# A change to a kernel

A Trainium2 kernel in raw Bass for eight cores. Each change is traced through the code before it is run; then its result is given, and at the end why.

## The inputs

From the reference program:

~~~python
kernel_name = 'mk_macaron_d1_jaxref_4096_d1529a'
def setup_inputs(seed: int = 0):
    np.random.seed(seed)
    _w = jnp.asarray
    def _L0_attn_setup():
        import jax, jax.numpy as jnp
        import numpy as np
        BH = 32
        BW = 32
        key = jax.random.key(seed)
        k1, k2, k3, k4 = jax.random.split(key, 4)
        B, S, K, N = (2, 2048, 4096, 4096)
        data = jax.random.normal(k1, (B, S, K), dtype=jnp.float32)
        weight = jax.random.normal(k2, (N, K), dtype=jnp.float32) * 0.02
        bias = jax.random.normal(k3, (N,), dtype=jnp.float32) * 0.02
        Nb, Kb = (N // BH, K // BW)
        block_on = jax.random.uniform(k4, (Nb, Kb)) < 0.3
        mask = jnp.repeat(jnp.repeat(block_on, BH, axis=0), BW, axis=1).astype(jnp.int32)
        return {'data': data, 'mask': mask, 'weight': weight, 'bias': bias}
    _L0_attn_in = _L0_attn_setup()
    def _L0_ffn_setup():
        import jax, jax.numpy as jnp
        import numpy as np
        O, G, GS = (4096, 32, 128)
        I = G * GS
        B, S = (2, 2048)
        key = jax.random.key(seed)
        k1, k2, k3, k4, k5 = jax.random.split(key, 5)
        x = jax.random.normal(k1, (B, S, I), dtype=jnp.float32)
        qweight = jax.random.randint(k2, (O, G, GS), 0, 16, dtype=jnp.int32)
        scales = jax.random.uniform(k3, (O, G, 1), dtype=jnp.float32) * 0.05 + 0.001
        scaled_zeros = jax.random.normal(k4, (O, G, 1), dtype=jnp.float32) * 0.05
        bias = jax.random.normal(k5, (O,), dtype=jnp.float32) * 0.02
        return {'x': x, 'qweight': qweight, 'scales': scales, 'scaled_zeros': scaled_zeros, 'bias': bias}
    _L0_ffn_in = _L0_ffn_setup()
    _d = {
        "L0_attn_data": _L0_attn_in["data"],
        "L0_attn_mask": _L0_attn_in["mask"],
        "L0_attn_weight": _L0_attn_in["weight"],
        "L0_attn_bias": _L0_attn_in["bias"],
        "L0_ffn_qweight": _L0_ffn_in["qweight"],
        "L0_ffn_scales": _L0_ffn_in["scales"],
        "L0_ffn_scaled_zeros": _L0_ffn_in["scaled_zeros"],
        "L0_ffn_bias": _L0_ffn_in["bias"],
    }
    _x0 = _d["L0_attn_data"]
    _d["L0_attn_data"] = jax.random.normal(jax.random.fold_in(jax.random.key(seed), 1), (4, 2048, 4096), dtype=_x0.dtype)
    del _x0
    return _d
~~~

## The kernel

This version passes the check below. Lines that stand in the diff are not repeated here, as marked.

~~~python
import ml_dtypes
import numpy as np
from contextlib import ExitStack
import concourse.bass as bass
import concourse.mybir as mybir
from concourse.bass_utils import run_bass_kernel_spmd
F32 = mybir.dt.float32
# ... lines 8 to 14 stand in the diff
D = 4096
TOK = 1024
EPS = 1e-5
NB = 8
NS = 8
NG = 4
# ... lines 21 to 42 stand in the diff
    return before[-1] if before else None
# ... lines 44 to 49 stand in the diff
    qd = nc.dram_tensor("qd", [NS * NG * 4, 128, 1024], I16, kind="ExternalInput").ap()
    wd = nc.dram_tensor("wd", [WTILES, 128, 512], F32, kind="ExternalInput").ap()
    md = nc.dram_tensor("md", [128, 128 * 256], I32, kind="ExternalInput").ap()
    sd = nc.dram_tensor("sd", [32, D], F32, kind="ExternalInput")
    zd = nc.dram_tensor("zd", [32, D], F32, kind="ExternalInput")
    fb = nc.dram_tensor("fb", [1, D], F32, kind="ExternalInput")
    ab = nc.dram_tensor("ab", [1, D], F32, kind="ExternalInput")
    idn = nc.dram_tensor("idn", [128, 128], BF16, kind="ExternalInput").ap()
    y = nc.dram_tensor("y", [TOK, D], F32, kind="ExternalOutput").ap()
    st = ExitStack()
    E = st.enter_context
# ... lines 61 to 67 stand in the diff
    mv = E(nc.sbuf_tensor("mv", [128, 2 * NB], F32))
    istd = E(nc.sbuf_tensor("istd", [128, NB], F32))
# ... lines 70 to 98 stand in the diff
    p_tr = sem("pe_piece_transposed")
    v_prod = sem("v_q_times_scale")
    v_w = sem("v_chunk_dequantized")
    v_wm = sem("v_tile_masked")
    v_ev = sem("v_accumulated")
    v_te = sem("v_piece_copied")
    v_bn = sem("v_bnstats")
    v_agg = sem("v_aggregated")
    v_eps = sem("v_eps")
    v_rcp = sem("v_reciprocal")
    v_neg = sem("v_negmean")
    v_mr = sem("v_mask_summed")
    v_bm = sem("v_blockmask")
    a_istd = sem("a_istd")
# ... lines 113 to 130 stand in the diff
        else:
            eng.wait_ge(p_acc, 7 * (8 * l + s) + t + 1)
    def copied(eng, l, t, k):
# ... lines 134 to 209 stand in the diff
            sc.wait_ge(v_rcp, n)
            sc.activation(istd[:, t:t + 1], mv[:, 2 * t + 1:2 * t + 2], AF.Sqrt).then_inc(a_istd, 1)
            sc.wait_ge(a_istd, n)
            sc.wait_ge(v_neg, n)
# ... lines 214 to 256 stand in the diff
                    copy_transposed(l, t)
                elif t:
# ... lines 259 to 340 stand in the diff
            else:
                v.scalar_tensor_tensor(r, ps[t][:], 0.5, r, ALU.mult, ALU.add).then_inc(v_ev, 1)
        def slab_stats(l, s, t):
            if l:
                v.wait_ge(v_ev, 8 * (8 * (l - 1) + s) + t + 1)
                if s == 0:
                    v.wait_ge(v_agg, 8 * (l - 1) + t + 1)
# ... lines 348 to 437 stand in the diff
                copied(te, l, *tr_before(l, t, k))
            elif l:
# ... lines 440 to 453 stand in the diff
                    copied(te, l, *tr_last(l, t))
            for kk in range(8):
                if t == 0 and kk % 2 == 0:
# ... lines 457 to 464 stand in the diff
                    ins.then_inc(p_acc, 1)
                if tr is not None and kk % 2 == 1:
                    transpose_piece(tr[0], tr[1], kk // 2)
        te.wait_ge(s_id, 16)
        for k in range(4):
# ... lines 470 to 479 stand in the diff
                for t in range(4):
                    block(G, t, (l, t + 2))
                block(G + 1, 0, (l, 6))
                block(G + 1, 1, (l, 7))
                for gg, t0 in ((1, 2), (0, 4), (1, 4)):
                    for t in range(t0, t0 + 2 if t0 == 2 else NB):
# ... lines 486 to 492 stand in the diff
        blk.gpsimd(gpsimd_program)
        blk.vector(vector_program)
        blk.tensor(tensor_program)
    st.close()
    return nc
_CACHE = {}
def _get_nc():
    if "nc" not in _CACHE:
        _CACHE["nc"] = build_nc()
    return _CACHE["nc"]
def kernel(L0_attn_data, L0_attn_mask, L0_attn_weight, L0_attn_bias,
           L0_ffn_qweight, L0_ffn_scales, L0_ffn_scaled_zeros, L0_ffn_bias):
    def by_position(a):
        n = a.shape[0]
        return np.ascontiguousarray(a.reshape(n, 128, 32).transpose(0, 2, 1).reshape(n, D))
    def tiles(w):
        return w.reshape(128, 8, 4, 128, 32).transpose(1, 4, 3, 2, 0).reshape(8, 32, 128, 512)
    x = by_position(np.asarray(L0_attn_data, dtype=np.float32).reshape(8192, D))
    q = tiles(np.asarray(L0_ffn_qweight).reshape(D, D).astype(np.int16))
    qd = np.ascontiguousarray(q.reshape(8, 16, 2, 128, 512).transpose(0, 1, 3, 2, 4).reshape(128, 128, 1024))
    wd = np.ascontiguousarray(tiles(np.asarray(L0_attn_weight, dtype=np.float32)).reshape(256, 128, 512))
    mask = np.asarray(L0_attn_mask).astype(np.int8).reshape(128, 32, 128, 32)
    md = np.ascontiguousarray(mask.transpose(2, 0, 1, 3)).reshape(128, 128 * 1024).view(np.int32)
    sd = by_position(np.asarray(L0_ffn_scales, dtype=np.float32).reshape(D, 32).T)
    zd = by_position(np.asarray(L0_ffn_scaled_zeros, dtype=np.float32).reshape(D, 32).T)
    fb = by_position(np.asarray(L0_ffn_bias, dtype=np.float32).reshape(1, D))
    ab = by_position(np.asarray(L0_attn_bias, dtype=np.float32).reshape(1, D))
    idn = np.eye(128).astype(ml_dtypes.bfloat16)
    common = {"idn": idn, "qd": qd, "wd": wd, "md": md, "sd": sd, "zd": zd, "fb": fb, "ab": ab}
    in_maps = [dict(common, x_in=np.ascontiguousarray(x[TOK * c:TOK * (c + 1)]))
               for c in range(8)]
    nc = _get_nc()
    res = run_bass_kernel_spmd(nc, in_maps, core_ids=list(range(8)))
    out = np.concatenate([np.asarray(res.results[c]["y"]) for c in range(8)], axis=0)
    out = out.reshape(8192, 32, 128).transpose(0, 2, 1).reshape(4, 2048, D)
    return np.ascontiguousarray(out).astype(np.float32)
~~~

## The check

Each version is built for the chip and then run in the instruction-level simulator with its race detector on. The run must end, and the outputs must be finite and agree with the reference within bounds. A version can fail by a data race, a semaphore race, a deadlock, NaN or inf, wrong values, a read of memory that it has not written, or a refusal by the build. The simulator fills memory that was never written with NaN and refuses most reads of bytes that still belong to an earlier tile. The race detector takes semaphore waits and drains, with what follows from them, as order. Queue order serves between TensorE's matmuls and transposes, except in the row-tile case below; on another engine it does not order a compute instruction's write after an earlier compute instruction's read, whatever the distance. It also counts as data races, when nothing orders them, two engines on one PSUM bank and 32-partition quadrant, reads included; two matmuls from different row tiles of one tiling mode into one bank and quadrant; and two Pool instructions in which different Q7 cores both read or both write the same 16 partitions, the cores being counted from each operand's start partition. A wait on an engine's compute instruction covers its earlier compute instructions. Most reads of SBUF or PSUM bytes last written under another tensor's name are refused, padding included.

## Change 1, to the kernel above

~~~diff
--- before.py
+++ after.py
@@ -8,7 +8,6 @@
 BF16 = mybir.dt.bfloat16
 I16 = mybir.dt.int16
 I32 = mybir.dt.int32
-I8 = mybir.dt.int8
 AF = mybir.ActivationFunctionType
 ALU = mybir.AluOpType
 AX = mybir.AxisListType
@@ -21,22 +20,40 @@
 NGRP = 3 * NS * NG
 NMASK = 64
 WTILES = 256
+def ring_slot(G):
+    if G < 3:
+        return G
+    if G < 63:
+        return 2 if G == 31 else (1 - G % 2 if G < 31 else G % 2)
+    return 2 if G == 63 else (1, 0, 2)[(G - 64) % 3]
+def ring_before(G):
+    return max([k for k in range(G) if ring_slot(k) == ring_slot(G)], default=-1)
+DQ_ORDER = ([(G, c) for G in range(30) for c in range(4)] + [(31, 0), (31, 1)]
+            + [(30, c) for c in range(4)] + [(31, 2), (31, 3)]
+            + [(G, c) for G in range(64, NGRP) for c in range(4)])
+DQ_NO = {chunk: n + 1 for n, chunk in enumerate(DQ_ORDER)}
+def q_uses(G, c):
+    return len([1 for k, d in DQ_ORDER[:DQ_NO[G, c]] if d == c and ring_slot(k) == ring_slot(G)])
 def w_slot(i):
-    return i % 3 if i < 16 else (i - 16) % 6
+    return (i - 16) % 6 if 16 <= i < 240 else i % 2
 def w_uses(i):
     return len([k for k in range(i + 1) if w_slot(k) == w_slot(i)])
 def w_before(i):
     return max([k for k in range(i) if w_slot(k) == w_slot(i)], default=-1)
-def by_act(l, k):
-    return k < (2 if l else 1)
+def by_act(l, t, k):
+    return k < 1 if l else t == 7 and k < 2
+def by_pool(l, t, k):
+    return not by_act(l, t, k)
 def copied_by_act(l, t, k):
     return k >= 2 if l else t < 7
+def copied_by_dve(l, t, k):
+    return not copied_by_act(l, t, k)
 def pieces(l, t, k, which):
     return len([1 for n in range(32 * l + 4 * t + k + 1) if which(n // 32, n // 4 % 8, n % 4)])
 def tr_bank(l, t, k):
     if l == 0:
         return 4 + k if t < 4 else t + k % (8 - t)
-    return k + t if t < 2 else 4 + k
+    return k if t < 2 else 4 + k
 def tr_before(l, t, k):
     b = tr_bank(l, t, k)
     before = [(u, m) for u in range(t + 1) for m in range(4) if (u, m) < (t, k) and tr_bank(l, u, m) == b]
@@ -44,6 +61,13 @@
 def tr_last(l, b):
     last = [(u, m) for u in range(8) for m in range(4) if tr_bank(l, u, m) == b]
     return last[-1] if last else None
+def masks_with(G):
+    at = [k for k in range(5, 28) if k % 4]
+    if G not in at:
+        return 0, 0
+    n = at.index(G)
+    first = 4 * n if n < 10 else 40 + 3 * (n - 10)
+    return first, first + (4 if n < 10 else 3)
 def build_nc():
     nc = bass.Bass("TRN2", target_bir_lowering=False, dynamic_dma_scratch_size=256)
     x_in = nc.dram_tensor("x_in", [TOK, D], F32, kind="ExternalInput").ap()
@@ -61,7 +85,7 @@
     R = E(nc.sbuf_tensor("R", [128, NB * D], F32))
     xnT = E(nc.sbuf_tensor("xnT", [128, NB * D], BF16))
     ring = [E(nc.sbuf_tensor(f"ring{i}", [128, 4096], BF16)) for i in range(2)]
-    bias_sb = E(nc.sbuf_tensor("bias_sb", [128, 256], F32))
+    bias_sb = E(nc.sbuf_tensor("bias_sb", [128, 512], BF16))
     stats = E(nc.sbuf_tensor("stats", [128, NB * 48], F32))
     idn_sb = E(nc.sbuf_tensor("idn_sb", [128, 128], BF16))
     bm = E(nc.sbuf_tensor("bm", [128, 128], BF16))
@@ -70,29 +94,28 @@
     nmi = E(nc.sbuf_tensor("nmi", [128, NB], F32))
     stU = ExitStack()
     S4 = stU.enter_context(nc.sbuf_tensor("S4", [128, 512], F32))
-    zf = stU.enter_context(nc.sbuf_tensor("zf", [128, 512], F32))
     Z4 = stU.enter_context(nc.sbuf_tensor("Z4", [128, 512], BF16))
     bmsum = stU.enter_context(nc.sbuf_tensor("bmsum", [128, 128], F32))
     stU.close()
-    wst = [E(nc.sbuf_tensor(f"wst{i}", [128, 512], F32)) for i in range(3)]
-    stX = ExitStack()
-    xnp = [stX.enter_context(nc.sbuf_tensor(f"xnp{i}", [128, 1024], BF16)) for i in range(3)]
-    stX.close()
+    wst = [E(nc.sbuf_tensor(f"wst{i}", [128, 512], F32)) for i in range(2)]
+    stC = ExitStack()
+    ring.append(stC.enter_context(nc.sbuf_tensor("ring2", [128, 4096], BF16)))
+    stC.close()
     stM = ExitStack()
-    mk = [stM.enter_context(nc.sbuf_tensor(f"mk{i}", [128, 512], I32)) for i in range(3)]
+    mk = [stM.enter_context(nc.sbuf_tensor(f"mk{i}", [128, 512], I32)) for i in range(4)]
     stM.close()
-    wst += [E(nc.sbuf_tensor(f"wst{i}", [128, 512], F32)) for i in range(3, 6)]
+    wst += [E(nc.sbuf_tensor(f"wst{i}", [128, 512], F32)) for i in range(2, 6)]
     ps = [E(nc.psum_tensor(f"ps{t}", [128, 512], F32)) for t in range(NB)]
     def sem(name):
         return E(nc.semaphore(name))
+    s_id = sem("idn_in")
     s_x = [[sem(f"x_in{t}_{h}") for h in range(2)] for t in range(NB)]
-    s_q = [[sem(f"q_in{r}_{c}") for c in range(4)] for r in range(2)]
+    s_q = [[sem(f"q_in{r}_{c}") for c in range(4)] for r in range(3)]
     s_S = sem("S_in")
-    s_zf = sem("zf_in")
+    s_Z = sem("Z_in")
     s_b = sem("bias_in")
-    s_m = [sem(f"mask_in{i}") for i in range(3)]
+    s_m = [sem(f"mask_in{i}") for i in range(4)]
     s_wt = [sem(f"wt_in{i}") for i in range(6)]
-    s_id = sem("idn_in")
     s_y = sem("y_out")
     p_acc = sem("pe_slab_of_block")
     p_free = sem("pe_chunk_read")
@@ -113,18 +136,18 @@
     a_nmi = sem("a_nmi")
     a_xn = sem("a_piece")
     a_te = sem("a_piece_copied")
-    a_z = sem("a_zeros")
+    a_pf = sem("a_bias_in_bank")
     g_xn = sem("g_piece")
     g_half = sem("g_bias_halved")
-    g_b = sem("g_bias")
+    g_b = sem("g_bias_added")
     def Rap(t, c, n):
         return R[:, t * D + c:t * D + c + n]
+    def piece(t, k):
+        return xnT[:, t * D + 1024 * k:t * D + 1024 * (k + 1)]
     def chunk(G, c):
-        return ring[G % 2][:, 1024 * c:1024 * (c + 1)]
-    def dq_no(G):
-        return G + 1 if G < 32 else 32 if G < 64 else G - 31
-    def z_no(l, s):
-        return s + 1 if l == 0 else 9 + s
+        return ring[ring_slot(G)][:, 1024 * c:1024 * (c + 1)]
+    def slab_no(l, s):
+        return s if l == 0 else 8 + s
     def block_done(eng, l, s, t):
         if t == 7:
             eng.wait_ge(p_free, 16 * (8 * l + s + 1))
@@ -134,76 +157,71 @@
         if copied_by_act(l, t, k):
             eng.wait_ge(a_te, pieces(l, t, k, copied_by_act))
         else:
-            eng.wait_ge(v_te, pieces(l, t, k, lambda *a: not copied_by_act(*a)))
+            eng.wait_ge(v_te, pieces(l, t, k, copied_by_dve))
     def normalized(eng, l, t, k):
-        if by_act(l, k):
-            eng.wait_ge(a_xn, pieces(l, t, k, lambda a, b, c: by_act(a, c)))
+        if by_act(l, t, k):
+            eng.wait_ge(a_xn, pieces(l, t, k, by_act))
         else:
-            eng.wait_ge(g_xn, pieces(l, t, k, lambda a, b, c: not by_act(a, c)))
+            eng.wait_ge(g_xn, pieces(l, t, k, by_pool))
     def sync_program(sy):
         def load_scales(l, s):
             if l or s:
-                sy.wait_ge(v_w, 4 * dq_no(32 * l + 4 * s - 1))
+                sy.wait_ge(v_w, 16 * slab_no(l, s))
             if l == 2 and s == 0:
                 sy.wait_ge(v_wm, WTILES)
             sy.dma_start(out=S4[:], in_=bass.AP(sd, 512 * s, [[D, 32], [0, 4], [1, 512]])).then_inc(s_S, 16)
-        def load_zeros(l, s):
-            if l or s:
-                sy.wait_ge(a_z, z_no(l, s) - 1)
-            if l == 2 and s == 0:
-                sy.wait_ge(v_wm, WTILES)
-            sy.dma_start(out=zf[:], in_=bass.AP(zd, 512 * s, [[D, 32], [0, 4], [1, 512]])).then_inc(s_zf, 16)
-        def load_q(G):
-            for c in range(4):
-                if G >= 2:
-                    sy.wait_ge(p_free, 4 * (G - 2) + c + 1)
+        def load_q(G, c0, c1):
+            for c in range(c0, c1):
+                if ring_before(G) >= 0:
+                    sy.wait_ge(p_free, 4 * ring_before(G) + c + 1)
+                if G == 31:
+                    sy.wait_ge(v_mr, NMASK)
                 sy.dma_start(out=chunk(G, c).bitcast(I16),
-                             in_=qd[4 * (G % 32) + c]).then_inc(s_q[G % 2][c], 16)
+                             in_=qd[4 * (G % 32) + c]).then_inc(s_q[ring_slot(G)][c], 16)
+        def load_mask(m):
+            if m >= 4:
+                sy.wait_ge(v_mr, m - 3)
+            else:
+                sy.wait_ge(p_free, 12)
+            sy.dma_start(out=mk[m % 4][:], in_=md[:, 512 * m:512 * (m + 1)]).then_inc(s_m[m % 4], 16)
         def load_wt(G):
             for i in range(8 * (G - 32), 8 * (G - 32) + 8):
-                if i < 3:
+                if w_before(i) >= 0:
+                    sy.wait_ge(v_wm, w_before(i) + 1)
+                elif w_slot(i) >= 2:
+                    sy.wait_ge(p_free, 4 * 32)
+                else:
                     sy.wait_ge(v_w, 4 * 32)
                     sy.wait_ge(v_bm, 1)
-                elif 16 <= i < 22 and w_slot(i) >= 3:
-                    sy.wait_ge(p_tr, 64)
-                else:
-                    sy.wait_ge(v_wm, w_before(i) + 1)
                 sy.dma_start(out=wst[w_slot(i)][:], in_=wd[i]).then_inc(s_wt[w_slot(i)], 16)
-        def load_bias(l, s, h):
-            n = 16 * l + 2 * s + h
-            if n:
-                sy.wait_ge(g_b, 8 * n)
-            b = ab if l == 1 else fb
-            sy.dma_start(out=bias_sb[:],
-                         in_=bass.AP(b, 512 * s + 256 * h, [[0, 128], [1, 256]])).then_inc(s_b, 16)
         def load_x(t):
             for h in range(2):
                 sy.dma_start(out=Rap(t, 2048 * h, 2048),
                              in_=x_in[128 * t:128 * (t + 1), 2048 * h:2048 * (h + 1)]).then_inc(s_x[t][h], 16)
+        load_q(0, 0, 1)
+        load_scales(0, 0)
+        load_q(0, 1, 4)
+        load_x(0)
         sy.dma_start(out=idn_sb[:], in_=idn).then_inc(s_id, 16)
-        load_scales(0, 0)
-        load_zeros(0, 0)
-        load_q(0)
-        load_x(0)
-        load_q(1)
+        load_q(1, 0, 4)
         for t in range(1, NB):
             load_x(t)
-        load_bias(0, 0, 0)
-        load_zeros(0, 1)
-        for G in range(2, NGRP):
-            l, s, g = G // 32, (G // 4) % 8, G % 4
-            if l != 1 and g == 0:
-                load_scales(l, s)
-                if l == 2 and s == 0:
-                    load_zeros(l, s)
-            if l == 1:
-                load_wt(G)
-            else:
-                load_q(G)
-            if g % 2 == 0:
-                load_bias(l, s, g // 2)
-            if l != 1 and g == 1 and s < 7:
-                load_zeros(l, s + 1)
+        load_q(2, 0, 4)
+        for G in range(3, 30):
+            if G % 4 == 0:
+                load_scales(0, G // 4)
+            load_q(G, 0, 4)
+            for m in range(*masks_with(G)):
+                load_mask(m)
+        load_q(31, 0, 2)
+        load_q(30, 0, 4)
+        load_q(31, 2, 4)
+        for G in range(32, 64):
+            load_wt(G)
+        for G in range(64, NGRP):
+            if G % 4 == 0:
+                load_scales(2, G // 4 % 8)
+            load_q(G, 0, 4)
     def scalar_program(sc):
         def normalize(l, t):
             n = 8 * l + t + 1
@@ -214,43 +232,25 @@
             sc.activation(nmi[:, t:t + 1], mv[:, 2 * t:2 * t + 1], AF.Identity,
                           scale=istd[:, t:t + 1]).then_inc(a_nmi, 1)
             sc.wait_ge(a_nmi, n)
-            if t == 0 and l == 1:
-                sc.wait_ge(v_mr, NMASK)
-            if t == 0 and l == 2:
-                sc.wait_ge(v_wm, WTILES)
             for k in range(4):
-                if not by_act(l, k):
-                    continue
-                i = 32 * l + 4 * t + k
-                if i >= 3:
-                    sc.wait_ge(p_tr, i - 2)
-                sc.activation(xnp[i % 3][:], Rap(t, 1024 * k, 1024), AF.Identity,
-                              scale=istd[:, t:t + 1], bias=nmi[:, t:t + 1]).then_inc(a_xn, 1)
+                if by_act(l, t, k):
+                    sc.activation(piece(t, k), Rap(t, 1024 * k, 1024), AF.Identity,
+                                  scale=istd[:, t:t + 1], bias=nmi[:, t:t + 1]).then_inc(a_xn, 1)
         def copy_transposed(l, t):
             for k in range(4):
-                if not copied_by_act(l, t, k):
-                    continue
-                sc.wait_ge(p_tr, 32 * l + 4 * t + k + 1)
-                sc.activation(xnT[:, t * D + 1024 * k:t * D + 1024 * (k + 1)],
-                              ps[tr_bank(l, t, k)][:].bitcast(BF16), AF.Identity).then_inc(a_te, 1)
-        def cast_zeros(l, s):
-            sc.wait_ge(s_zf, 16 * z_no(l, s))
-            if s:
-                sc.wait_ge(v_w, 4 * dq_no(32 * l + 4 * s - 1))
-            sc.activation(Z4[:], zf[:], AF.Identity).then_inc(a_z, 1)
-        def load_mask(m):
-            if m >= 3:
-                sc.wait_ge(v_mr, m - 2)
-            else:
-                sc.wait_ge(p_tr, 32)
-            sc.dma_start(out=mk[m % 3][:], in_=md[:, 512 * m:512 * (m + 1)]).then_inc(s_m[m % 3], 16)
+                if copied_by_act(l, t, k):
+                    sc.wait_ge(p_tr, 32 * l + 4 * t + k + 1)
+                    sc.activation(piece(t, k), ps[tr_bank(l, t, k)][:].bitcast(BF16),
+                                  AF.Identity).then_inc(a_te, 1)
+        def fill_bank(l, s, t):
+            sc.wait_ge(s_b, 16 * (8 * l + s + 1))
+            sc.wait_ge(v_ev, 8 * (8 * l + s - 1) + t + 1)
+            sc.activation(ps[t][:], bias_sb[:], AF.Identity).then_inc(a_pf, 1)
         def store(s, t):
             sc.wait_ge(v_ev, 8 * (16 + s) + t + 1)
             sc.dma_start(out=y[128 * t:128 * (t + 1), 512 * s:512 * (s + 1)],
                          in_=Rap(t, 512 * s, 512)).then_inc(s_y, 16)
         for l in range(3):
-            if l != 1:
-                cast_zeros(l, 0)
             for t in range(NB):
                 normalize(l, t)
                 if l == 0:
@@ -259,82 +259,85 @@
                     copy_transposed(l, t - 1)
             if l:
                 copy_transposed(l, 7)
-            for s in range(NS):
-                if l == 0:
-                    for m in range(9 * s - 2 if s else 0, min(9 * s + 7, NMASK)):
-                        load_mask(m)
-                if l != 1 and s < 7:
-                    cast_zeros(l, s + 1)
-                if l == 2:
-                    for t in range(NB):
-                        store(s, t)
+            for s in range(1, NS):
+                for t in range(NB):
+                    fill_bank(l, s, t)
+                    if l == 2:
+                        store(s - 1, t)
+        for t in range(NB):
+            store(7, t)
         sc.wait_ge(s_y, 16 * NS * NB)
     def gpsimd_program(g):
+        def load_zeros(l, s):
+            if l or s:
+                g.wait_ge(v_w, 16 * slab_no(l, s))
+            if l == 2 and s == 0:
+                g.wait_ge(v_wm, WTILES)
+            g.dma_start(out=Z4[:], in_=bass.AP(zd, 512 * s, [[D, 32], [0, 4], [1, 512]])).then_inc(s_Z, 16)
+        def load_bias(l, s):
+            if s == 1:
+                g.wait_ge(g_b, 8 * (l + 1))
+            elif l or s:
+                g.wait_ge(a_pf, 56 * l + max(8 * (s - 1), 0))
+            b = ab if l == 1 else fb
+            g.dma_start(out=bias_sb[:], in_=bass.AP(b, 512 * s, [[0, 128], [1, 512]])).then_inc(s_b, 16)
         def normalize(l, t):
             g.wait_ge(a_nmi, 8 * l + t + 1)
-            if t == 0 and l == 1:
-                g.wait_ge(v_mr, NMASK)
-            if t == 0 and l == 2:
-                g.wait_ge(v_wm, WTILES)
             for k in range(4):
-                if by_act(l, k):
-                    continue
-                i = 32 * l + 4 * t + k
-                if i >= 3:
-                    g.wait_ge(p_tr, i - 2)
-                g.tensor_scalar(xnp[i % 3][:], Rap(t, 1024 * k, 1024), istd[:, t:t + 1],
-                                nmi[:, t:t + 1], ALU.mult, ALU.add).then_inc(g_xn, 1)
-        def add_bias(l, s, h):
-            g.wait_ge(s_b, 16 * (16 * l + 2 * s + h + 1))
+                if by_pool(l, t, k):
+                    g.tensor_scalar(piece(t, k), Rap(t, 1024 * k, 1024), istd[:, t:t + 1],
+                                    nmi[:, t:t + 1], ALU.mult, ALU.add).then_inc(g_xn, 1)
+        def add_bias(l):
+            g.wait_ge(s_b, 16 * (8 * l + 1))
             if l != 1:
                 g.tensor_scalar_mul(bias_sb[:], bias_sb[:], 0.5).then_inc(g_half, 1)
-                g.wait_ge(g_half, (16 if l == 2 else 0) + 2 * s + h + 1)
+                g.wait_ge(g_half, 2 if l else 1)
             for t in range(NB):
-                if s == 0:
-                    normalized(g, l, t, 1 if l else 0)
-                    normalized(g, l, t, 3)
-                r = Rap(t, 512 * s + 256 * h, 256)
-                g.tensor_tensor(r, bias_sb[:], r, ALU.add).then_inc(g_b, 1)
+                normalized(g, l, t, 0)
+                normalized(g, l, t, 3)
+                g.tensor_tensor(Rap(t, 0, 512), bias_sb[:], Rap(t, 0, 512), ALU.add).then_inc(g_b, 1)
+        load_zeros(0, 0)
+        load_bias(0, 0)
         for l in range(3):
             for t in range(NB):
                 normalize(l, t)
-            for s in range(NS):
-                for h in range(2):
-                    add_bias(l, s, h)
+            add_bias(l)
+            for s in range(1, NS):
+                load_bias(l, s)
+                if l != 1:
+                    load_zeros(l, s)
+            if l < 2:
+                load_bias(l + 1, 0)
+            if l == 1:
+                load_zeros(2, 0)
     def vector_program(v):
-        def dequantize(G, c):
-            l, s = G // 32, (G // 4) % 8
-            n = 4 * (dq_no(G) - 1) + c
-            v.wait_ge(s_q[G % 2][c], 16 * ((dq_no(G) - 1) // 2 + 1))
-            v.wait_ge(s_S, 16 * z_no(l, s))
+        def times_scale(G, c):
+            v.wait_ge(s_q[ring_slot(G)][c], 16 * q_uses(G, c))
+            v.wait_ge(s_S, 16 * (slab_no(G // 32, G // 4 % 8) + 1))
             w = chunk(G, c)
             v.tensor_tensor(w.rearrange("p (a b) -> p a b", a=2),
                             w.bitcast(I16).rearrange("p (a b) -> p a b", a=2),
                             bass.AP(S4, 0, [[512, 128], [0, 2], [1, 512]]), ALU.mult).then_inc(v_prod, 1)
-            v.wait_ge(v_prod, n + 1)
-            v.wait_ge(a_z, z_no(l, s))
-            v.tensor_tensor(w.rearrange("p (a b) -> p a b", a=2),
-                            w.rearrange("p (a b) -> p a b", a=2),
-                            bass.AP(Z4, 0, [[512, 128], [0, 2], [1, 512]]), ALU.add).then_inc(v_w, 1)
-        def mask_weights(G, c):
-            v.wait_ge(p_free, 4 * (G - 2) + c + 1)
-            for h in range(2):
-                i = 8 * (G - 32) + 2 * c + h
-                v.wait_ge(s_wt[w_slot(i)], 16 * w_uses(i))
-                if i == 0:
-                    v.wait_ge(v_bm, 1)
-                w = ring[G % 2][:, 1024 * c + 512 * h:1024 * c + 512 * (h + 1)]
-                v.tensor_tensor(w.rearrange("p (a b) -> p a b", a=4),
-                                wst[w_slot(i)][:].rearrange("p (a b) -> p a b", a=4),
-                                bass.AP(bm, 0, [[128, 128], [0, 4], [1, 128]]), ALU.mult).then_inc(v_wm, 1)
-        def prepare(G, c):
-            if 32 <= G < 64:
-                mask_weights(G, c)
-            else:
-                dequantize(G, c)
+        def plus_zero(G, c):
+            v.wait_ge(v_prod, DQ_NO[G, c])
+            v.wait_ge(s_Z, 16 * (slab_no(G // 32, G // 4 % 8) + 1))
+            w = chunk(G, c).rearrange("p (a b) -> p a b", a=2)
+            v.tensor_tensor(w, w, bass.AP(Z4, 0, [[512, 128], [0, 2], [1, 512]]), ALU.add).then_inc(v_w, 1)
+        def mask_tile(i):
+            G, kk = 32 + i // 8, i % 8
+            if kk % 2 == 0:
+                v.wait_ge(p_free, 4 * ring_before(G) + kk // 2 + 1)
+            v.wait_ge(s_wt[w_slot(i)], 16 * w_uses(i))
+            if i == 0:
+                v.wait_ge(v_bm, 1)
+            w = ring[ring_slot(G)][:, 512 * kk:512 * (kk + 1)]
+            v.tensor_tensor(w.rearrange("p (a b) -> p a b", a=4),
+                            wst[w_slot(i)][:].rearrange("p (a b) -> p a b", a=4),
+                            bass.AP(bm, 0, [[128, 128], [0, 4], [1, 128]]), ALU.mult).then_inc(v_wm, 1)
         def accumulate(l, s, t):
             block_done(v, l, s, t)
-            v.wait_ge(g_b, 16 * (8 * l + s) + 8 + t + 1)
+            if s == 0:
+                v.wait_ge(g_b, 8 * l + t + 1)
             r = Rap(t, 512 * s, 512)
             if l == 1:
                 v.tensor_tensor(r, ps[t][:], r, ALU.add).then_inc(v_ev, 1)
@@ -348,90 +351,176 @@
             else:
                 v.wait_ge(s_x[t][s // 4], 16)
             v.bn_stats(stats[:, 48 * t + 6 * s:48 * t + 6 * s + 6], Rap(t, 512 * s, 512)).then_inc(v_bn, 1)
-        def finish_stats(l, t, bn):
-            n = 8 * l + t + 1
+        def aggregate(l, t, bn):
             v.wait_ge(v_bn, bn)
             if l:
-                v.wait_ge(a_nmi, n - 8)
+                v.wait_ge(a_nmi, 8 * (l - 1) + t + 1)
             v.bn_aggr(mv[:, 2 * t:2 * t + 2], stats[:, 48 * t:48 * t + 48]).then_inc(v_agg, 1)
-            v.wait_ge(v_agg, n)
+        def eps_and_neg(l, t):
+            v.wait_ge(v_agg, 8 * l + t + 1)
             v.tensor_scalar_add(mv[:, 2 * t + 1:2 * t + 2], mv[:, 2 * t + 1:2 * t + 2], EPS).then_inc(v_eps, 1)
             v.tensor_scalar_mul(mv[:, 2 * t:2 * t + 1], mv[:, 2 * t:2 * t + 1], -1.0).then_inc(v_neg, 1)
-            v.wait_ge(v_eps, n)
+        def reciprocal(l, t):
+            v.wait_ge(v_eps, 8 * l + t + 1)
             v.reciprocal(mv[:, 2 * t + 1:2 * t + 2], mv[:, 2 * t + 1:2 * t + 2]).then_inc(v_rcp, 1)
         def sum_mask(m):
-            v.wait_ge(s_m[m % 3], 16 * (m // 3 + 1))
-            v.tensor_reduce(bmsum[:, 2 * m:2 * m + 2], mk[m % 3][:].rearrange("p (a b) -> p a b", a=2),
+            v.wait_ge(s_m[m % 4], 16 * (m // 4 + 1))
+            v.tensor_reduce(bmsum[:, 2 * m:2 * m + 2], mk[m % 4][:].rearrange("p (a b) -> p a b", a=2),
                             AX.X, ALU.add).then_inc(v_mr, 1)
-        def mask_share(s, g):
-            first = 9 * s - 5 + (4 if g == 2 else 0)
-            return max(first, 0), min(max(first + (5 if g == 2 else 4), 0), NMASK)
         def block_mask():
             v.wait_ge(v_mr, NMASK)
             v.tensor_single_scalar(bm[:], bmsum[:], 0.0, ALU.is_gt).then_inc(v_bm, 1)
         def copy_transposed(l, t):
             for k in range(4):
-                if copied_by_act(l, t, k):
-                    continue
-                v.wait_ge(p_tr, 32 * l + 4 * t + k + 1)
-                v.tensor_copy(xnT[:, t * D + 1024 * k:t * D + 1024 * (k + 1)],
-                              ps[tr_bank(l, t, k)][:].bitcast(BF16)).then_inc(v_te, 1)
-        for c in range(4):
-            dequantize(0, c)
+                if copied_by_dve(l, t, k):
+                    v.wait_ge(p_tr, 32 * l + 4 * t + k + 1)
+                    v.tensor_copy(piece(t, k), ps[tr_bank(l, t, k)][:].bitcast(BF16)).then_inc(v_te, 1)
+        def dequantize(G):
+            for c in range(4):
+                times_scale(G, c)
+                if c:
+                    plus_zero(G, c - 1)
+            plus_zero(G, 3)
+        def earlier_stats(G):
+            l, s, g = G // 32, G // 4 % 8, G % 4
+            if s == 0 or l == 2 or g == 3:
+                return []
+            return [(l + 1, s - 1, t) for t in range(3 * g, min(3 * g + 3, 8))]
+        def group_of_ffn(G, now):
+            stat = earlier_stats(now)
+            masks = list(range(*masks_with(G))) if G < 32 else []
+            for c in range(4):
+                times_scale(G, c)
+                if c < len(stat):
+                    slab_stats(*stat[c])
+                if c:
+                    plus_zero(G, c - 1)
+                if c >= 2 and masks:
+                    sum_mask(masks.pop(0))
+            plus_zero(G, 3)
+            for m in masks:
+                sum_mask(m)
+        def last_of_slab(G, now):
+            l, s = now // 32, now // 4 % 8
+            for t in range(4):
+                accumulate(l, s, t)
+                times_scale(G, t)
+                if t:
+                    plus_zero(G, t - 1)
+            plus_zero(G, 3)
+            for t in range(4, NB):
+                accumulate(l, s, t)
+        def last_of_slab_masked(G, now):
+            l, s = now // 32, now // 4 % 8
+            for t in range(NB):
+                accumulate(l, s, t)
+                mask_tile(8 * (G - 32) + t)
+        def boundary(l):
+            def bn(t):
+                return 64 * (l + 1) + 56 + t + 1
+            accumulate(l, 7, 0)
+            slab_stats(l + 1, 7, 0)
+            aggregate(l + 1, 0, bn(0))
+            eps_and_neg(l + 1, 0)
+            reciprocal(l + 1, 0)
+            accumulate(l, 7, 1)
+            slab_stats(l + 1, 7, 1)
+            for t in range(2, NB):
+                accumulate(l, 7, t)
+                aggregate(l + 1, t - 1, bn(t - 1))
+                eps_and_neg(l + 1, t - 1)
+                slab_stats(l + 1, 7, t)
+                reciprocal(l + 1, t - 1)
+                if t == 5:
+                    copy_transposed(l + 1, 0)
+            aggregate(l + 1, 7, bn(7))
+            eps_and_neg(l + 1, 7)
+            reciprocal(l + 1, 7)
+            copy_transposed(l + 1, 1)
+        dequantize(0)
         for t in range(NB):
             for s in range(NS):
                 slab_stats(0, s, t)
-            finish_stats(0, t, 8 * (t + 1))
+            aggregate(0, t, 8 * (t + 1))
+            eps_and_neg(0, t)
+            reciprocal(0, t)
             if t == 0:
-                for c in range(4):
-                    dequantize(1, c)
+                dequantize(1)
         copy_transposed(0, 7)
-        for l in range(3):
-            for s in range(NS):
-                for g in range(3):
-                    G = 32 * l + 4 * s + g
-                    for c in range(4):
-                        if s and l < 2 and (g == 0 or c % 2 == 0):
-                            slab_stats(l + 1, s - 1, c if g == 0 else 2 * g + 2 + c // 2)
-                        if s or g:
-                            prepare(G + 1, c)
-                    if l == 0 and g:
-                        for m in range(*mask_share(s, g)):
-                            sum_mask(m)
-                        if s == 7 and g == 2:
-                            block_mask()
-                G = 32 * l + 4 * s + 3
-                if s < 7:
-                    for t in range(NB):
-                        accumulate(l, s, t)
-                        if t < 4:
-                            prepare(G + 1, t)
-                elif l < 2:
-                    for t in range(NB):
-                        accumulate(l, s, t)
-                        slab_stats(l + 1, s, t)
-                        finish_stats(l + 1, t, 64 * (l + 1) + 56 + t + 1)
-                        if 1 <= t < 3:
-                            prepare(G + 1, 2 * t - 2)
-                            prepare(G + 1, 2 * t - 1)
-                        if t in (5, 6):
-                            copy_transposed(l + 1, t - 5)
-                    for t in range(2, NB):
-                        copy_transposed(l + 1, t)
-                        if 3 <= t < 5:
-                            prepare(G + 2, 2 * t - 6)
-                            prepare(G + 2, 2 * t - 5)
-                else:
-                    for t in range(NB):
-                        accumulate(l, s, t)
+        dequantize(2)
+        for now in range(2, 29):
+            if now % 4 == 3:
+                last_of_slab(now + 1, now)
+            else:
+                group_of_ffn(now + 1, now)
+            if now == 27:
+                block_mask()
+        times_scale(31, 0)
+        for t in range(3, 6):
+            slab_stats(1, 6, t)
+        plus_zero(31, 0)
+        times_scale(31, 1)
+        times_scale(30, 0)
+        plus_zero(31, 1)
+        times_scale(30, 1)
+        plus_zero(30, 0)
+        times_scale(30, 2)
+        plus_zero(30, 1)
+        times_scale(30, 3)
+        plus_zero(30, 2)
+        times_scale(31, 2)
+        plus_zero(30, 3)
+        times_scale(31, 3)
+        plus_zero(31, 2)
+        plus_zero(31, 3)
+        for t in range(6, NB):
+            slab_stats(1, 6, t)
+        for i in range(8):
+            mask_tile(i)
+        boundary(0)
+        for t in range(2, NB):
+            copy_transposed(1, t)
+            if t < 6:
+                mask_tile(2 * t + 4)
+                mask_tile(2 * t + 5)
+        for now in range(33, 61):
+            if now % 4 == 3:
+                last_of_slab_masked(now + 1, now)
+            else:
+                stat = earlier_stats(now)
+                for i in range(8 * (now - 31), 8 * (now - 31) + 8):
+                    mask_tile(i)
+                    if i % 2 and i % 8 // 2 < len(stat):
+                        slab_stats(*stat[i % 8 // 2])
+        for n, (l, s, t) in enumerate(earlier_stats(61)):
+            slab_stats(l, s, t)
+            mask_tile(240 + n)
+        for i in range(243, 256):
+            mask_tile(i)
+        for l, s, t in earlier_stats(62):
+            slab_stats(l, s, t)
+        dequantize(64)
+        boundary(1)
+        for t in range(2, NB):
+            if t < 6:
+                times_scale(65, t - 2)
+            copy_transposed(2, t)
+            if t < 6:
+                plus_zero(65, t - 2)
+        for now in range(64, 94):
+            if now % 4 == 3:
+                last_of_slab(now + 2, now)
+            else:
+                group_of_ffn(now + 2, now)
+        for t in range(NB):
+            accumulate(2, 7, t)
     def tensor_program(te):
         def weights_ready(G, c):
             if 32 <= G < 64:
                 te.wait_ge(v_wm, 8 * (G - 32) + 2 * c + 2)
             else:
-                te.wait_ge(v_w, 4 * (dq_no(G) - 1) + c + 1)
+                te.wait_ge(v_w, DQ_NO[G, c])
         def transpose_piece(l, t, k):
-            i = 32 * l + 4 * t + k
             normalized(te, l, t, k)
             b = tr_bank(l, t, k)
             if tr_before(l, t, k):
@@ -440,14 +529,16 @@
                 te.wait_ge(v_ev, 8 * (8 * l - 1) + b + 1)
             for j in range(8):
                 ins = te.matmul(ps[b][:].bitcast(BF16)[:, 128 * j:128 * (j + 1)],
-                                xnp[i % 3][:, 128 * j:128 * (j + 1)], idn_sb[:],
+                                piece(t, k)[:, 128 * j:128 * (j + 1)], idn_sb[:],
                                 start=True, stop=True, is_transpose=True)
             ins.then_inc(p_tr, 1)
         def block(G, t, tr=None):
-            l, s, g = G // 32, (G // 4) % 8, G % 4
-            if g == 0 and G:
-                te.wait_ge(v_ev, 8 * (8 * l + s - 1) + t + 1)
+            l, s, g = G // 32, G // 4 % 8, G % 4
+            if g == 0 and s:
+                te.wait_ge(a_pf, 56 * l + 8 * (s - 1) + t + 1)
             if g == 0 and s == 0:
+                if l:
+                    te.wait_ge(v_ev, 8 * (8 * l - 1) + t + 1)
                 for k in range(4):
                     copied(te, l, t, k)
                 if tr_last(l, t):
@@ -457,8 +548,8 @@
                     weights_ready(G, kk // 2)
                 k = 8 * g + kk
                 ins = te.matmul(ps[t][:], xnT[:, t * D + 128 * k:t * D + 128 * (k + 1)],
-                                ring[G % 2][:, 512 * kk:512 * (kk + 1)],
-                                start=(k == 0), stop=(k == 31))
+                                ring[ring_slot(G)][:, 512 * kk:512 * (kk + 1)],
+                                start=(k == 0 and s == 0), stop=(k == 31), skip_group_check=True)
                 if t == 7 and kk % 2 == 1:
                     ins.then_inc(p_free, 1)
                 elif k == 31:
@@ -470,10 +561,10 @@
             transpose_piece(0, 0, k)
         for t in range(NB):
             block(0, t)
-            if t < 7:
+            if t < 6:
                 for k in range(4):
                     transpose_piece(0, t + 1, k)
-            block(1, t)
+            block(1, t, (0, 7) if t == 6 else None)
         for l in range(3):
             G = 32 * l
             if l:
@@ -486,7 +577,8 @@
                         block(G + gg, t)
             for G in range(32 * l + 2, 32 * l + 32):
                 for t in range(NB):
-                    block(G, t, (l + 1, t - 6) if G % 32 == 31 and t >= 6 and l < 2 else None)
+                    tr = {5: 0, 7: 1}.get(t) if G % 32 == 31 and l < 2 else None
+                    block(G, t, None if tr is None else (l + 1, tr))
     with nc.Block() as blk:
         blk.sync(sync_program)
         blk.scalar(scalar_program)
~~~

### Trace

1. The diff, in order.
   - I8 goes. `ring_slot`, `ring_before`, `DQ_ORDER` and `q_uses` bring a third ring buffer. `w_slot`, `by_act` and `tr_bank` change, and `masks_with` is new.
   - SBUF: `bias_sb` becomes BF16 [128,512]; `zf` and `xnp` go; `ring2`, four `mk` and `wst2..5` share bytes; `wst0..1` lie over `S4`, `Z4`, `bmsum`.
   - Semaphores `s_Z` and `a_pf` are new; `s_q` and `s_m` grow; `s_zf` and `a_z` go.
   - sync: new load order. scalar: normalizes into `piece`, adds `fill_bank`. gpsimd: casting DMAs for zeros and bias. vector: reordered. tensor: `start` only at s == 0, transposes read `piece`.

2. Space is tight, so in bytes: R 131072, xnT 65536, rings 16384, bias 1024, stats 1536, idn and bm 512, mv/istd/nmi 128 give 216192. `wst0..1` add 4096 and the shared region 8192: 228480. The old sum was also 216192 + 12288 = 228480. Under 224 KiB less 256 (229120) it fits.

3. Can ring2, mk and wst2..5 collide? ring2 holds G = 2, 31, 63, 66 and so on. Mask loads 0..3 wait `p_free` 12, which is G = 2's last chunk. `load_q(31)` waits `v_mr` 64; `masks_with` gives 10·4 + 8·3 = 64 masks over 18 groups, the last at G = 27, before `block_mask` at now = 27. Tiles 18..21 first use wst2..5 and wait `p_free` 128, G = 31's last chunk. Tile 248 writes ring2 by VectorE, whose queue does not order it after tile 239's read. But `mask_tile(248)` waits for its DMA, which waited `v_wm` for `w_before(248)+1` = 247, so tile 239 is finished. Ordered.

4. wst0..1 over S4 (0..2047), Z4 (2048..3071), bmsum (3072..3583): tiles 0 and 1 wait `v_w` 128 and `v_bm`. `load_scales(2,0)` and `load_zeros(2,0)` wait `v_w` 128 and `v_wm` 256. Every buffer is rewritten in full under its own name before a read.

5. Does the ring order agree with the counts? G = 3 reuses 0, G = 30 reuses 28, 32 reuses 29, 33 reuses 30, 64 reuses 61, 65 reuses 62, 66 reuses 63. The vector code issues `plus_zero` as 31.0, 31.1, 30.0..30.3, 31.2, 31.3; `DQ_ORDER` lists the same, with numbers 121..128. The `times_scale` order matches too, so `v_prod` and `v_w` mean the right chunk. `s_q[2][0]` for G = 31 is 32, its second use.

6. In-place normalization: `piece(t, k)` lies in xnT, which PE reads through G = 31. normalize(l+1, t) follows `v_rcp`, which follows `accumulate(l,7,t)`, which waits `p_acc` (or `p_free` for t = 7) of that block. The copy back waits `p_tr`, so the transpose has read the piece. Both directions are closed.

7. Does accumulation onto ScalarE's bias work? The Trainium skill's PSUM page says ScalarE writes leave the has_written bits alone, and a matmul without first_mm adds where the bit is set. At s == 0 the start matmul and its output set all 512 columns over 128 partitions; no transpose enters that bank until its slab 7 is accumulated, and the next layer starts with `start` again. So the bits are set for s = 1..7 and the bias is kept. For layers 0 and 2, 0.5·(ps + fb) gives half the bias, as `g_half` does at s == 0; layer 1 adds the whole bias. The values agree.

8. Bank order: `fill_bank` waits `v_ev` 8(8l+s−1)+t+1 and PE waits `a_pf` 56l+8(s−1)+t+1. For l = 1, s = 1, t = 0 that is 57, the first fill after layer 0's 56. The bias buffer is reloaded after `a_pf` 56l+8(s−1), or `g_b` 8(l+1) for s = 1. Reads precede each overwrite.

9. Is a casting DMA allowed? `zd` and `fb` are F32 and the targets BF16; the DMA page gives casts to the GpSimd queue only, and both are `g.dma_start`. The small `dynamic_dma_scratch_size=256` is unchanged; the Trainium skill does not say what a builder requires there, so this stays a residual doubt.

10. Deadlock at boundary(0)? Transpose (1,0) sits in block(31,5) and needs normalize(1,0), after accumulate(0,7,0), and banks 0..3, after accumulates 0..3. Vector does 0..4 before it needs block 5. Block 7's transposes need (1,0) copied: VectorE copies at t == 5, ScalarE after normalize(1,1), whose statistics finish at t = 2. Pool reaches normalize(1,0) after `a_pf` 56, given by slab 6's accumulates. No cycle.

11. Later: block(33,0) needs tiles 8..15, issued after copies (1,2)..(1,5); those transposes stand in blocks (32,0..3), ahead of it. Before boundary(1), tiles to 255 need only `p_free` of G = 60 and 31, and `dequantize(64)` needs 61. Zeros (2,0) wait `a_pf` 112, which follows slab 6 of layer 1 at now = 59. Zeros (2,1) wait `g_b` 24 and `v_w` 144; G = 67 is done at now = 65 and G = 68 needs them at now = 66. Zeros (0,2) stand behind `a_pf` 8, given by now = 3's accumulates, and are needed at now = 7. All are met.

12. Statistics: `earlier_stats` covers t 0..2, 3..5, 6..7 of each earlier slab; slab 6 ends before either boundary, so bn(t) = 64(l+1)+56+t+1 counts rightly. `reciprocal` waits `v_eps`, and `aggregate` waits the previous `a_nmi`.

13. Pool's `add_bias` writes R columns 0..511 after `normalized` for pieces 0 and 3, so ScalarE's read of piece 0 and Pool's own reads are covered; `accumulate` at s == 0 waits `g_b`.

14. Forecast: no fault was found. The riskiest new access is PE accumulating onto ScalarE's bias, closed by `a_pf` and the bits left set by s == 0; next is ring2 under tile 248, closed by `v_wm` 247. The casting DMAs' scratch is the remaining doubt. The version should pass.

Verdict before the run: it passes the check (chance of passing: 80 in 100).

### Result

The version passed the check.

## Why change 1 passed

A near version failed with a data race:

~~~text
RaceCondition: Single-core race (core 0)
READ(bias_sb) without proper synchronization with prior op WRITE(bias_sb) that updates bias_in to 144, but this READ only waited on bias_in >= 128. The prior op is SDMA packets on SWDGE queue 0 (qPoolDynamic) engines 0,1,2,3,4,5,6,7,8,9,10,11,12,13,14,15 (#16 on engine 0).
Prior Instruction I-2256 :  PL DMACopy out=[dt.bfloat16@bias_sb_set:[[512, 128], [1, 512]]] in=[dt.float32@ab_set:[[0, 128], [1, 512]]] queue=qPoolDynamic mode=Copy oob_is_err=True cce_op=AluOpType.bypass single_packet=False ant_dge_precooked=False  update:S[bias_in]+=16
[cut]
~~~

From that version to this one:

~~~diff
--- before.py
+++ after.py
@@ -279,5 +279,5 @@
                 g.wait_ge(g_b, 8 * (l + 1))
             elif l or s:
-                g.wait_ge(a_pf, 56 * l + 8 * (s - 1))
+                g.wait_ge(a_pf, 56 * l + max(8 * (s - 1), 0))
             b = ab if l == 1 else fb
             g.dma_start(out=bias_sb[:], in_=bass.AP(b, 512 * s, [[0, 128], [1, 512]])).then_inc(s_b, 16)
~~~

The place most easily broken is the reload of `bias_sb` at a layer boundary. ScalarE reads that buffer in `fill_bank` for s = 1 to 7, eight times each, so a layer adds 56 to `a_pf`. The next layer's s = 0 load must wait for all of them.

The line `g.wait_ge(a_pf, 56 * l + max(8 * (s - 1), 0))` gives 56 at l = 1 and 112 at l = 2. Without the `max`, s = 0 gives 48 and 104, so the eight fills of slab 7 may still be open when the Pool queue rewrites the buffer.

The near version's message fits. I-2256 copies `ab_set` into `bias_sb_set`, which is layer 1, and takes `bias_in` to 144. That is the ninth load, `load_bias(1, 0)`. The read waited for 128, which is what `fill_bank(0, 7, t)` asks by `16 * (8 * l + s + 1)`. The reading instruction is cut from the message, but no other wait on `s_b` asks for 128: `add_bias` asks for 16, 144 and 272.

The deciding rule comes from the code and the message: a buffer's reload must be ordered after its last read, as by a wait for a count that covers that read. For s of 2 or more, `8 * (s - 1)` equals the fills already issued in that layer, and s = 1 waits on `g_b`, the Pool adds that are the last reads of the s = 0 load.

On a chip. No chip run of this version is shown, and a pass in the simulator leaves that open.

The trace in hindsight. The forecast was right. Step 8 is the step that mattered. Its words "reloaded after `a_pf` 56l+8(s−1), or `g_b` 8(l+1) for s = 1" are false at s = 0: they give 48 for l = 1, where the code's `max` gives 56. That is the near version's wait, so its "Reads precede each overwrite" did not follow from it; step 10's `a_pf` 56 and step 11's 112 are right.

Step 3's "after tile 239's read" is false: tile 239 sits in `wst1`, and the last tile in `wst2..5` is 237. `w_before(248)` is 246, so `v_wm` 247 covers it.

The pass settles step 9's doubt about DMA scratch for this builder. No step rested on left-out lines.

To carry over. When a buffer's reload is guarded by a count formula over layers and slabs, evaluate it at the first slab of a later layer, where a term such as `8 * (s - 1)` turns negative, and compare it with the number of reads already issued.
